# A change to a kernel

A Trainium2 kernel in Tile for eight cores. Each change is traced through the code before it is run; then its result is given, and at the end why.

## The inputs

From the reference program:

~~~python
kernel_name = 'mk_sandwich_d1_jaxref_r4_e464f4'
def setup_float32(seed: int=0):
    np.random.seed(seed)
    _w = jnp.asarray
    def _L0_attn_setup():
        import jax, jax.numpy as jnp
        import numpy as np
        EPS = 1e-06
        N_HEADS = 16
        def _stable_softmax(x):
            x_max = jax.lax.stop_gradient(jnp.max(x, axis=-1, keepdims=True))
            exp_x = jnp.exp(jnp.clip(x - x_max, -50.0, 50.0))
            return exp_x / (jnp.sum(exp_x, axis=-1, keepdims=True) + EPS)
        key = jax.random.key(0)
        k1, k2, k3 = jax.random.split(key, 3)
        B, S, D = (2, 512, 256)
        x = jax.random.normal(k1, (B, S, D), dtype=jnp.float32)
        Wqkv = jax.random.normal(k2, (3 * D, D), dtype=jnp.float32) * 0.02
        Wout = jax.random.normal(k3, (D, D), dtype=jnp.float32) * (0.02 / np.sqrt(2))
        return {'x': x, 'Wqkv': Wqkv, 'Wout': Wout}
    _L0_attn_in = _L0_attn_setup()
    def _L0_ffn_setup():
        import jax, jax.numpy as jnp
        import numpy as np
        D_IN, D_HID = (256, 1024)
        def _ternary(key, shape):
            return jax.random.randint(key, shape, -1, 2).astype(jnp.float32)
        def _tlin(x, w, s):
            return jnp.einsum('bsi,oi->bso', x, w) * s
        key = jax.random.key(0)
        ks = jax.random.split(key, 12)
        inv = lambda fan: 1.0 / np.sqrt(fan).astype(np.float32)
        return {'x': jax.random.normal(ks[0], (4, 512, D_IN), dtype=jnp.float32), 'w1_w': _ternary(ks[1], (D_HID, D_IN)), 'w1_s': jax.random.uniform(ks[2], (D_HID,), dtype=jnp.float32) * inv(D_IN), 'w2_w': _ternary(ks[3], (D_HID, D_IN)), 'w2_s': jax.random.uniform(ks[4], (D_HID,), dtype=jnp.float32) * inv(D_IN), 'h1_w': _ternary(ks[5], (D_HID, D_HID)), 'h1_s': jax.random.uniform(ks[6], (D_HID,), dtype=jnp.float32) * inv(D_HID), 'h2_w': _ternary(ks[7], (D_HID, D_HID)), 'h2_s': jax.random.uniform(ks[8], (D_HID,), dtype=jnp.float32) * inv(D_HID), 'w3_w': _ternary(ks[9], (D_IN, D_HID)), 'w3_s': jax.random.uniform(ks[10], (D_IN,), dtype=jnp.float32) * inv(D_HID)}
    _L0_ffn_in = _L0_ffn_setup()
    _d = {'L0_attn_x': _L0_attn_in['x'], 'L0_attn_Wqkv': _L0_attn_in['Wqkv'], 'L0_attn_Wout': _L0_attn_in['Wout'], 'L0_ffn_w1_w': _L0_ffn_in['w1_w'], 'L0_ffn_w1_s': _L0_ffn_in['w1_s'], 'L0_ffn_w2_w': _L0_ffn_in['w2_w'], 'L0_ffn_w2_s': _L0_ffn_in['w2_s'], 'L0_ffn_h1_w': _L0_ffn_in['h1_w'], 'L0_ffn_h1_s': _L0_ffn_in['h1_s'], 'L0_ffn_h2_w': _L0_ffn_in['h2_w'], 'L0_ffn_h2_s': _L0_ffn_in['h2_s'], 'L0_ffn_w3_w': _L0_ffn_in['w3_w'], 'L0_ffn_w3_s': _L0_ffn_in['w3_s']}
    _x0 = _d['L0_attn_x']
    _d['L0_attn_x'] = jax.random.normal(jax.random.fold_in(jax.random.key(0), 1), (4, 1024, 256), dtype=_x0.dtype)
    del _x0
    return _d
def setup_inputs():
    return {k: jnp.asarray(v).astype(jnp.bfloat16) for k, v in setup_float32(0).items()}
~~~

## The kernel

This version passes the check below.

~~~python
import contextlib
import concourse.bass as bass
import concourse.tile as tile
from concourse import mybir
from concourse.libnrt import PhysicalAddress, get_dma_mask_from_physical, logical_to_physical_core_id
BF = mybir.dt.bfloat16
F32 = mybir.dt.float32
ALU = mybir.AluOpType
ACT = mybir.ActivationFunctionType
PSUM = bass.MemoryType.PSUM
ET = mybir.EngineType
BLOCKS = ((0, 128), (128, 128), (256, 128), (384, 128))
AVN = 2
LAT = {"P": 200, "A": 200, "D": 150, "G": 80}
SWITCH = 1283
class Task:
    def __init__(self, eng, cost, deps, emit, prio, alloc=None, n=0, frees=()):
        self.eng, self.cost, self.deps, self.emit, self.prio = eng, cost, [d for d in deps if d is not None], emit, prio
        self.alloc, self.n, self.frees = alloc, n, frees
        self.end = None
    def ready(self):
        t = 0
        for d in self.deps:
            if d.end is None:
                return None
            same = d.eng == self.eng
            t = max(t, d.end + (0 if same and self.eng in "PA" else 130 if same else LAT[d.eng]))
        return t
class Scheduler:
    def __init__(self, start):
        self.tasks, self.free = [], {e: start for e in "PADG"}
        self.slots = {"s": [start] * 3, "m": [start] * 2}
        self.taken = {"s": 0, "m": 0}
        self.gelu = False
        self.cols = []
    def add(self, *a, **k):
        self.tasks.append(Task(*a, **k))
        return self.tasks[-1]
    def slot_time(self, kind, n):
        w, k = self.slots[kind], self.taken[kind]
        return max(w[(k + i) % len(w)] for i in range(n))
    def run(self):
        todo = {e: [t for t in self.tasks if t.eng == e] for e in "PADG"}
        exps = sum(t.prio == "exp" for t in todo["A"])
        spairs = sum(t.alloc == "s" for t in todo["P"])
        while any(todo.values()):
            best = None
            for e in "PADG":
                cands = []
                for t in todo[e]:
                    r = t.ready()
                    if r is None:
                        continue
                    pool = t.alloc
                    if pool == "m*":
                        pool = "m"
                        if spairs == 0 and self.slot_time("s", t.n) < self.slot_time("m", t.n):
                            pool = "s"
                    if pool:
                        r = max(r, self.slot_time(pool, t.n))
                    cands.append((max(r, self.free[e]), t, pool))
                if not cands:
                    continue
                if e == "A":
                    gel = [c for c in cands if c[1].prio == "gelu"]
                    other = [c for c in cands if c[1].prio != "gelu"]
                    if gel and other and not self.gelu:
                        starving = not any(t.prio >= 100 and t.ready() is not None for t in todo["P"])
                        cands = gel if starving else other
                    elif gel and other:
                        cands = gel
                first = min(c[0] for c in cands)
                pr = lambda c: (c[1].prio if not isinstance(c[1].prio, str) else 0, c[0])
                c = min((c for c in cands if c[0] <= first + (20 if e == "P" else 0)), key=pr)
                if best is None or c[0] < best[0][0]:
                    best = (c, e)
            assert best is not None, "no task can run"
            (start, t, pool), e = best
            if e == "A":
                g = t.prio == "gelu"
                if (g and not self.gelu) or (t.prio == "exp" and self.gelu):
                    start += SWITCH
                    self.gelu = g
                exps -= t.prio == "exp"
            t.end = start + t.cost
            self.free[e] = t.end
            if pool:
                w, k = self.slots[pool], self.taken[pool]
                t.held = [(pool, (k + i) % len(w)) for i in range(t.n)]
                for kind, i in t.held:
                    w[i] = 1 << 60
                self.taken[pool] += t.n
                spairs -= t.alloc == "s"
            t.pool = pool
            for owner, i in t.frees:
                kind, k = owner.held[i]
                self.slots[kind][k] = t.end + LAT[e]
            todo[e].remove(t)
            t.emit()
def input_shard_spec():
    return {"L0_attn_x": (("core_a", "core_b"), None, None)}
def kernel(tc, ins, outs):
    with contextlib.ExitStack() as es:
        Kernel(tc, ins, outs[0], es).run()
class Kernel:
    def __init__(self, tc, ins, out, es):
        self.tc, self.nc, self.ins, self.out, self.es = tc, tc.nc, ins, out, es
        pool = lambda **k: es.enter_context(tc.tile_pool(**k))
        self.cp = pool(name="const", bufs=1)
        self.wk = pool(name="work", bufs=2)
        self.pp = pool(name="pt", bufs=20)
        self.ps_s = pool(name="ps_s", bufs=3, space=PSUM)
        self.ps_m = pool(name="ps_m", bufs=2, space=PSUM)
    def run(self):
        self.loads()
        self.consts()
        self.main()
    def loads(self):
        nc, cp, ins = self.nc, self.cp, self.ins
        x = ins["L0_attn_x"][0, :, :]
        self.xs = xs = cp.tile([128, 8, 256], BF, name="xs")
        xv = x.rearrange("(h i p) d -> p i h d", h=2, p=128)
        for i in range(4):
            (nc.sync if i == 0 else nc.scalar).dma_start(out=xs[:, 2 * i:2 * i + 2, :], in_=xv[:, i, :, :])
        def wT(name, rows, cols):
            t = cp.tile([128, cols // 128, rows], BF, name=name + "T")
            nc.sync.dma_start_transpose(out=t[:], in_=ins[name][:, :])
            return t
        self.wqkvT = wT("L0_attn_Wqkv", 768, 256)
        srow = cp.tile([32, 128], BF, name="srow")
        nc.vector.memset(srow[:], 0.0)
        for i, n in enumerate(("w1", "w2", "h1", "h2")):
            nc.sync.dma_start(out=srow[8 * i:8 * i + 8, :], in_=ins[f"L0_ffn_{n}_s"][:].rearrange("(m p) -> m p", p=128))
        self.srow = srow
        self.s3 = cp.tile([128, 256], BF, name="s3")
        nc.sync.dma_start(out=self.s3[:], in_=ins["L0_ffn_w3_s"][:].unsqueeze(0).to_broadcast([128, 256]))
        self.woT = wT("L0_attn_Wout", 256, 256)
        self.raw = {}
        for n, r, c in (("w1", 1024, 256), ("w2", 1024, 256), ("h1", 1024, 1024), ("h2", 1024, 1024), ("w3", 256, 1024)):
            self.raw[n] = wT(f"L0_ffn_{n}_w", r, c)
        half = nc.sync.partition_id() % 2
        self.xo = []
        for b, (q0, nq) in enumerate(BLOCKS):
            t = cp.tile([128, 256], BF, name=f"xo{b}")
            nc.sync.dma_start(out=t[0:nq, :], in_=x[bass.ds(nc.sync.snap(half * 512 + q0), nq), :])
            self.xo.append(t)
        self.half = nc.tensor.snap(nc.tensor.partition_id() % 2)
    def consts(self):
        nc, cp = self.nc, self.cp
        warm = cp.tile([128, 1], F32, name="warm")
        self.ones = cp.tile([128, 256], BF, name="ones")
        nc.vector.memset(self.ones[:], 1.0)
        self.mhalf = cp.tile([128, 1], F32, name="mhalf")
        nc.gpsimd.memset(self.mhalf[:], -0.5)
        nc.scalar.activation(out=warm[:], in_=self.mhalf[:], func=ACT.Exp)
        self.ident = ident = cp.tile([128, 128], BF, name="ident")
        nc.gpsimd.memset(ident[:], 1.0)
        nc.gpsimd.affine_select(out=ident[:], in_=ident[:], compare_op=ALU.is_equal, fill=0.0, base=0, pattern=[[-1, 128]], channel_multiplier=1)
        msk = cp.tile([128, 4, 2], F32, name="msk")
        nc.gpsimd.memset(msk[:], 1.0)
        nc.gpsimd.affine_select(out=msk[:], in_=msk[:], compare_op=ALU.is_ge, fill=0.0, base=0, pattern=[[-32, 4], [-16, 2]], channel_multiplier=1)
        nc.gpsimd.affine_select(out=msk[:], in_=msk[:], compare_op=ALU.is_ge, fill=0.0, base=15, pattern=[[32, 4], [16, 2]], channel_multiplier=-1)
        self.m2 = m2 = cp.tile([128, 2], F32, name="m2")
        nc.gpsimd.tensor_tensor(out=msk[:, 0:2, :], in0=msk[:, 0:2, :], in1=msk[:, 2:4, :], op=ALU.add)
        nc.gpsimd.tensor_tensor(out=m2[:], in0=msk[:, 0, :], in1=msk[:, 1, :], op=ALU.add)
        self.KT = cp.tile([128, 2, 1024], BF, name="KT")
        self.Qm = cp.tile([128, 2, 2, 512], BF, name="Qm")
        self.V = cp.tile([128, 8, 16, 17], BF, name="V")
        nc.gpsimd.memset(self.V[:, :, :, 16:17], 1.0)
        self.xT = cp.tile([128, 2, 1024], BF, name="xT")
    def s_slot(self):
        return self.ps_s.tile([128, 2, 512], F32, name="s")
    def rstd(self, var, tag):
        n = var.shape[1]
        p = var.shape[0]
        r = self.wk.tile([128, n], F32, name="r" + tag, bufs=4)
        self.nc.vector.tensor_scalar(out=var, in0=var, scalar1=1e-5, scalar2=None, op0=ALU.add)
        self.nc.gpsimd.tensor_tensor(out=r[0:p, :], in0=var, in1=self.mhalf[0:p, :].to_broadcast([p, n]), op=ALU.pow)
        return r[0:p, :]
    def stats(self, src, tag):
        nc, wk = self.nc, self.wk
        p = src.shape[0]
        st = wk.tile([128, 6], F32, name="st" + tag)
        mv = wk.tile([128, 2], F32, name="mv" + tag)
        nc.vector.bn_stats(out=st[0:p, :], in_=src)
        nc.vector.bn_aggr(out=mv[0:p, :], in_=st[0:p, :])
        return mv[0:p, 0:1], self.rstd(mv[0:p, 1:2], tag)
    def p_stats(self, p):
        nc, wk = self.nc, self.wk
        mv = wk.tile([128, 2, 2], F32, name="mv1", bufs=4)
        sts = [wk.tile([128, 6], F32, name=f"st1{h}") for h in range(2)]
        for h in range(2):
            nc.vector.bn_stats(out=sts[h][:], in_=self.xs[:, 2 * p + h, :])
        for h in range(2):
            nc.vector.bn_aggr(out=mv[:, h, :], in_=sts[h][:])
        self.st1[p] = mv, self.rstd(mv[:, :, 1], "1")
    def p_norm(self, p):
        self.p_xn(p)
        self.p_turn(p)
    def p_xn(self, p):
        nc = self.nc
        mv, r = self.st1.pop(p)
        self.xn[p] = xn = self.wk.tile([128, 2, 256], BF, name="xn")
        for h in range(2):
            nc.vector.tensor_scalar(out=xn[:, h, :], in0=self.xs[:, 2 * p + h, :], scalar1=mv[:, h, 0:1], scalar2=r[:, h:h + 1], op0=ALU.subtract, op1=ALU.mult)
    def p_turn(self, p):
        pT = self.m_bank().bitcast(BF)[:, 0:512].rearrange("p (h d t) -> p h d t", h=2, d=2)
        for h in range(2):
            for d in range(2):
                self.nc.tensor.transpose(out=pT[:, h, d, :], in_=self.xn[p][:, h, d * 128:(d + 1) * 128], identity=self.ident[:])
        self.pT[p] = pT
    def xT_of(self, p, d):
        return self.xT[:, d, :].rearrange("p (h t) -> p h t", h=2)[:, :, p * 128:(p + 1) * 128]
    def p_xT(self, p):
        self.nc.vector.tensor_copy(out=self.xT[:].rearrange("p d (h t) -> p h d t", h=2)[:, :, :, p * 128:(p + 1) * 128], in_=self.pT.pop(p))
    def p_k(self, p, bank=None, evac=True):
        nc, W = self.nc, self.wqkvT
        self.pk[p] = pk = (self.m_bank() if bank is None else bank).rearrange("p (g h t) -> p g h t", g=2, h=2)
        for g in range(2):
            for d in range(2):
                nc.tensor.matmul(pk[:, g, :, :], lhsT=W[:, d, 256 + g * 128:256 + (g + 1) * 128], rhs=self.xT_of(p, d), start=d == 0, stop=d == 1)
        if evac:
            self.p_kev(p)
    def p_kev(self, p):
        o = self.KT[:, :, p * 256:(p + 1) * 256].rearrange("p g (h t) -> p g h t", h=2)
        if p == 0:
            self.nc.scalar.copy(out=o, in_=self.pk[p])
        else:
            self.nc.vector.tensor_copy(out=o, in_=self.pk[p])
    def p_q(self, q0, nq, bank=None, evac=True):
        nc, W = self.nc, self.wqkvT
        self.pq[q0] = pq = (self.m_bank() if bank is None else bank)[:, 0:2 * nq].rearrange("p (g t) -> p g t", g=2)
        for d in range(2):
            rhs = self.xT[:, d, bass.ds(self.half * 512 + q0, nq)]
            for g in range(2):
                nc.tensor.matmul(pq[:, g, :], lhsT=W[:, d, g * 128:(g + 1) * 128], rhs=rhs, start=d == 0 and g == 0, stop=d == 1, skip_group_check=True)
        if evac:
            self.p_qev(0)
    def p_qev(self, b):
        q0, nq = BLOCKS[b]
        self.nc.vector.tensor_tensor(out=self.Qm[:, :, :, q0:q0 + nq], in0=self.pq[q0].unsqueeze(2).to_broadcast([128, 2, 2, nq]),
                                     in1=self.m2[:].unsqueeze(1).unsqueeze(3).to_broadcast([128, 2, 2, nq]), op=ALU.mult)
    def p_v(self, p):
        nc = self.nc
        self.pv[p] = pv = self.m_bank().rearrange("p (t h d) -> p t h d", t=2, d=16)
        for h in range(2):
            for d in range(2):
                nc.tensor.matmul(pv[:, h, :, :], lhsT=self.xT[:, d, h * 512 + p * 128:h * 512 + (p + 1) * 128], rhs=self.wqkvT[:, d, 512:768], start=d == 0, stop=d == 1)
    def p_vev(self, p):
        self.nc.vector.tensor_copy(out=self.V[:, 2 * p:2 * p + 2, :, 0:16], in_=self.pv[p])
    def p_scales(self):
        self.psc = self.m_bank().bitcast(BF)[:, 0:32]
        self.nc.tensor.transpose(out=self.psc, in_=self.srow[:], identity=self.ident[0:32, 0:32])
    def p_scev(self):
        nc = self.nc
        nc.vector.tensor_copy(out=self.sc[:], in_=self.psc)
        nc.vector.tensor_scalar(out=self.sc[:, 8:16], in0=self.sc[:, 8:16], scalar1=0.5, scalar2=None, op0=ALU.mult)
    def s_pair(self, t):
        nc = self.nc
        b, kt, nk = self.periods[t]
        q0, nq = BLOCKS[b]
        ss = [self.s_slot(), self.s_slot()]
        for k in range(nk):
            for g in range(2):
                for j in range(4):
                    c = (k * 2 + g) * 2 * nq
                    nc.tensor.matmul(ss[j // 2][:, j % 2, c:c + 2 * nq], lhsT=self.KT[32 * j:32 * j + 32, g, (kt + k) * 128:(kt + k + 1) * 128],
                                     rhs=self.Qm[32 * j:32 * j + 32, g, :, q0:q0 + nq], start=True, stop=True)
        return ss
    def exp_unit(self, s):
        P = self.pp.tile([128, 2, 512], BF, name="P")
        self.nc.scalar.activation(out=P[:].rearrange("p a b -> p (a b)"), in_=s[:].rearrange("p a b -> p (a b)"), func=ACT.Exp, scale=0.25)
        return P
    def attention(self):
        add, nc = self.sch.add, self.nc
        P = {}
        exp_of, av_prev, group = {}, None, []
        for t, (b, kt, nk) in enumerate(self.periods):
            cell = {}
            def s_emit(t=t, cell=cell):
                cell["s"] = self.s_pair(t)
            sp = add("P", 480, self.need(b, kt, nk) + [self.last_s], s_emit, 0, alloc="s", n=2)
            self.last_s = sp
            es = []
            for h in range(2):
                def e_emit(t=t, h=h, cell=cell):
                    P[t, h] = self.exp_unit(cell["s"][h])
                es.append(add("A", 904, [sp, self.last_e], e_emit, "exp", frees=[(sp, h)]))
                self.last_e = es[-1]
            group.append((t, es))
            if len(group) == AVN or kt + nk == 8:
                items, group = group, []
                first = self.periods[items[0][0]][1] == 0
                cell = {}
                def av_emit(items=items, cell=cell):
                    cell["p"] = self.av_mm([(t, [P[t, 0], P[t, 1]]) for t, _ in items])
                deps = [e for _, es in items for e in es] + self.vneed(kt, nk)
                av = add("P", 420 * len(items) * nk, deps + [av_prev], av_emit, 30 if kt + nk < 8 else 5, alloc="m*", n=1)
                def ev_emit(b=b, first=first, cell=cell):
                    self.av_sum(b, first, cell["p"])
                ev = add("D", 350, [av, self.av_ev.get(b)], ev_emit, 1, frees=[(av, 0)])
                self.av_ev[b] = ev
                if kt + nk == 8:
                    self.post(b, ev)
    def av_mm(self, items):
        nc = self.nc
        b, kt0, nk = self.periods[items[0][0]]
        nq = BLOCKS[b][1]
        kts = len(items) * nk
        pa = self.m_bank()[0:nq, 0:272].rearrange("p (h d) -> p h d", d=17)
        first = True
        for t, Ps in items:
            _, kt, nk = self.periods[t]
            for k in range(nk):
                for j in range(4):
                    for g in range(2):
                        for i in range(2):
                            H, c = g * 8 + 2 * j + i, ((k * 2 + g) * 2 + i) * nq
                            nc.tensor.matmul(pa[:, H, :], lhsT=Ps[j // 2][:, j % 2, c:c + nq], rhs=self.V[:, kt + k, H, :],
                                             start=first, stop=kt + k == kt0 + kts - 1 and H == 15, skip_group_check=True)
                            first = False
        return pa
    def av_sum(self, b, first, pa):
        nc, nq = self.nc, BLOCKS[b][1]
        if first:
            self.av[b] = self.wk.tile([128, 16, 17], F32, name="av")[0:nq, :, :]
            nc.vector.tensor_copy(out=self.av[b], in_=pa)
        else:
            nc.vector.tensor_tensor(out=self.av[b], in0=pa, in1=self.av[b], op=ALU.add)
    def post(self, b, ev):
        add, nc, wk = self.sch.add, self.nc, self.wk
        q0, nq = BLOCKS[b]
        c = {}
        def norm():
            av = self.av[b]
            den = wk.tile([128, 16], F32, name="den")[0:nq, :]
            nc.vector.tensor_scalar(out=den, in0=av[:, :, 16], scalar1=1e-6, scalar2=None, op0=ALU.add)
            rden = wk.tile([128, 16], F32, name="rden")[0:nq, :]
            nc.vector.reciprocal(out=rden, in_=den)
            c["o"] = wk.tile([128, 256], BF, name="o")[0:nq, :]
            nc.vector.tensor_tensor(out=c["o"].rearrange("p (h d) -> p h d", d=16), in0=av[:, :, 0:16], in1=rden.unsqueeze(2).to_broadcast([nq, 16, 16]), op=ALU.mult)
        d1 = add("D", 840, [ev], norm, 0)
        def turn(src, dst, dep, bufs):
            def t1():
                c["pT"] = self.m_bank().bitcast(BF)[:, 0:2 * nq].rearrange("p (d t) -> p d t", d=2)
                for d in range(2):
                    nc.tensor.transpose(out=c["pT"][:, d, :], in_=c[src][:, d * 128:(d + 1) * 128], identity=self.ident[0:nq, 0:nq])
            p = add("P", 140, [dep], t1, 1, alloc="m*", n=1)
            def t2():
                c[dst] = wk.tile([128, 2, 128], BF, name=dst, bufs=bufs)[:, :, 0:nq]
                nc.vector.tensor_copy(out=c[dst], in_=c["pT"])
            return add("D", 200, [p], t2, 0, frees=[(p, 0)])
        d2 = turn("o", "oT", d1, 2)
        def proj():
            c["pa"] = self.m_bank()[0:nq, 0:256]
            for d in range(2):
                nc.tensor.matmul(c["pa"], lhsT=c["oT"][:, d, :], rhs=self.woT[:, d, :], start=d == 0, stop=d == 1)
        p2 = add("P", 262, [d2], proj, 1, alloc="m*", n=1)
        def evac():
            c["t"] = wk.tile([128, 256], F32, name="t2")[0:nq, :]
            nc.vector.tensor_copy(out=c["t"], in_=c["pa"])
        d3 = add("D", 331, [p2], evac, 0, frees=[(p2, 0)])
        def st2():
            c["s2"] = self.stats(c["t"], "2")
        d4 = add("D", 740, [d3], st2, 0)
        g4 = add("G", 660, [d4], lambda: None, 0)
        def resid():
            mu, r = c["s2"]
            nc.vector.tensor_scalar(out=c["t"], in0=c["t"], scalar1=mu, scalar2=r, op0=ALU.subtract, op1=ALU.mult)
            c["x1"] = wk.tile([128, 256], F32, name="x1", bufs=4)[0:nq, :]
            nc.vector.tensor_tensor(out=c["x1"], in0=c["t"], in1=self.xo[b][0:nq, :], op=ALU.add)
            c["s3"] = self.stats(c["x1"], "3")
        d5 = add("D", 1650, [g4], resid, 0)
        g5 = add("G", 660, [d5], lambda: None, 0)
        def ln():
            mu, r = c["s3"]
            c["xn"] = wk.tile([128, 256], BF, name="xn3")[0:nq, :]
            nc.vector.tensor_scalar(out=c["xn"], in0=c["x1"], scalar1=mu, scalar2=r, op0=ALU.subtract, op1=ALU.mult)
        d6 = add("D", 323, [g5], ln, 0)
        d7 = turn("xn", "x1T", d6, 4)
        self.ffn(b, c, d7)
    def ffn(self, b, c, x1t):
        add, nc, wk, R = self.sch.add, self.nc, self.wk, self.raw
        q0, nq = BLOCKS[b]
        last = b == len(BLOCKS) - 1
        base = 100 + 10 * b
        ns = 66 if nq == 128 else 35
        ev = lambda n: round((n * nq + 62) / 0.96)
        view = lambda p, m: p[:, 0:m * nq].rearrange("p (m t) -> p m t", t=nq)
        scale = lambda i, m0, m: self.sc[:, 8 * i + m0:8 * i + m0 + m].unsqueeze(2).to_broadcast([128, m, nq])
        sc12 = self.sc[:, 0:16].rearrange("p (w m) -> p w m", w=2)
        hs = []
        def tiles():
            c["hT"] = wk.tile([128, 8, 128], BF, name="hT")[:, :, 0:nq]
            c["z"] = wk.tile([128, 2, 8, 128], F32, name="z")[:, :, :, 0:nq]
            c["th"] = wk.tile([128, 8, 128], F32, name="th")[:, :, 0:nq]
        zs = []
        for q in range(4):
            def mm(q=q):
                if q == 0:
                    tiles()
                c["p", q] = view(self.m_bank(), 4).rearrange("p (w m) t -> p w m t", w=2)
                for w, Wt in enumerate((R["w1"], R["w2"])):
                    for mi in range(2):
                        m = q * 2 + mi
                        for d in range(2):
                            nc.tensor.matmul(c["p", q][:, w, mi, :], lhsT=Wt[:, d, m * 128:(m + 1) * 128], rhs=c["x1T"][:, d, :], start=d == 0, stop=d == 1)
            p = add("P", 8 * ns, [x1t], mm, base, alloc="m*", n=1)
            def evac(q=q):
                m = slice(q * 2, q * 2 + 2)
                nc.vector.tensor_tensor(out=c["z"][:, :, m, :], in0=c["p", q], in1=sc12[:, :, m].unsqueeze(3).to_broadcast([128, 2, 2, nq]), op=ALU.mult)
            zs.append(add("D", ev(4), [p], evac, 2, frees=[(p, 0)]))
            step = 1 if last else 2
            if (q + 1) % step == 0:
                m0, m1 = (q + 1 - step) * 2, (q + 1) * 2
                def tanh(m0=m0, m1=m1):
                    nc.scalar.activation(out=c["th"][:, m0:m1, :], in_=c["z"][:, 0, m0:m1, :], func=ACT.Tanh, scale=0.5)
                def mul(m0=m0, m1=m1):
                    nc.vector.tensor_tensor(out=c["z"][:, 1, m0:m1, :], in0=c["z"][:, 0, m0:m1, :], in1=c["z"][:, 1, m0:m1, :], op=ALU.mult)
                def gate(m0=m0, m1=m1):
                    nc.vector.scalar_tensor_tensor(out=c["hT"][:, m0:m1, :], in0=c["th"][:, m0:m1, :], scalar=1.0, in1=c["z"][:, 1, m0:m1, :], op0=ALU.add, op1=ALU.mult)
                a = add("A", round((m1 - m0) * nq * 0.833 + 93), zs[-step:], tanh, -1)
                d = add("D", ev(m1 - m0), zs[-step:], mul, 3)
                hs.append(add("D", ev(m1 - m0), [a, d], gate, 3))
        cur, cdeps = "hT", hs
        for li, Wt in enumerate((R["h1"], R["h2"])):
            key, pre = f"g{li}", f"pre{li}"
            def out_tiles(key=key, pre=pre):
                c[key] = wk.tile([128, 8, 128], BF, name=key)[:, :, 0:nq]
                c[pre] = wk.tile([128, 8, 128], F32, name=pre)[:, :, 0:nq]
            evs = []
            if last:
                prev = None
                for kq in range(4):
                    def mm(kq=kq, Wt=Wt, cur=cur, li=li, out_tiles=out_tiles):
                        if kq == 0:
                            out_tiles()
                            c["b", li] = [view(self.m_bank(), 4) for _ in range(2)]
                        for k in (2 * kq, 2 * kq + 1):
                            for m in range(8):
                                nc.tensor.matmul(c["b", li][m // 4][:, m % 4, :], lhsT=Wt[:, k, m * 128:(m + 1) * 128], rhs=c[cur][:, k, :],
                                                 start=k == 0 and m % 4 == 0, stop=k == 7, skip_group_check=True)
                    prev = add("P", 16 * ns, [cdeps[kq], prev], mm, base, **(dict(alloc="m*", n=2) if kq == 0 else {}))
                    if kq == 0:
                        owner = prev
                for q in range(4):
                    def evac(q=q, li=li, pre=pre):
                        m = 2 * q
                        nc.vector.tensor_tensor(out=c[pre][:, m:m + 2, :], in0=c["b", li][q // 2][:, m % 4:m % 4 + 2, :], in1=scale(2 + li, m, 2), op=ALU.mult)
                    evs.append([add("D", ev(2), [prev], evac, 2, frees=[(owner, q // 2)] if q % 2 else ())])
            else:
                for m2 in range(4):
                    def mm(m2=m2, Wt=Wt, cur=cur, out_tiles=out_tiles):
                        if m2 == 0:
                            out_tiles()
                        c["p", m2] = p = view(self.m_bank(), 2)
                        for m in range(2):
                            mm_ = m2 * 2 + m
                            for k in range(8):
                                nc.tensor.matmul(p[:, m, :], lhsT=Wt[:, k, mm_ * 128:(mm_ + 1) * 128], rhs=c[cur][:, k, :], start=k == 0, stop=k == 7)
                    p = add("P", 16 * ns, cdeps, mm, base + 1 + li, alloc="m*", n=1)
                    def evac(m2=m2, li=li, pre=pre):
                        nc.vector.tensor_tensor(out=c[pre][:, m2 * 2:m2 * 2 + 2, :], in0=c["p", m2], in1=scale(2 + li, m2 * 2, 2), op=ALU.mult)
                    evs.append(add("D", ev(2), [p], evac, 2, frees=[(p, 0)]))
                evs = [evs]
            cdeps = []
            n = len(evs)
            for i, e in enumerate(evs):
                def gelu(i=i, n=n, key=key, pre=pre):
                    m = slice(i * 8 // n, (i + 1) * 8 // n)
                    nc.scalar.activation(out=c[key][:, m, :], in_=c[pre][:, m, :], func=ACT.Gelu)
                cdeps.append(add("A", round(8 // n * nq * 0.833 + 93), e, gelu, "gelu"))
            cur = key
        def out():
            c["py"] = self.m_bank()[0:nq, 0:256]
            for k in range(8):
                nc.tensor.matmul(c["py"], lhsT=c[cur][:, k, :], rhs=R["w3"][:, k, :], start=k == 0, stop=k == 7)
        p = add("P", 1050, cdeps, out, base + 3, alloc="m*", n=1)
        def evac():
            c["t4"] = wk.tile([128, 256], F32, name="t4")[0:nq, :]
            nc.vector.tensor_tensor(out=c["t4"], in0=c["py"], in1=self.s3[0:nq, :], op=ALU.mult)
        d = add("D", 331, [p], evac, 0, frees=[(p, 0)])
        def st4():
            c["s4"] = self.stats(c["t4"], "4")
        d = add("D", 740, [d], st4, 4)
        g = add("G", 660, [d], lambda: None, 0)
        def fin():
            mu, r = c["s4"]
            nc.vector.tensor_scalar(out=c["t4"], in0=c["t4"], scalar1=mu, scalar2=r, op0=ALU.subtract, op1=ALU.mult)
            f = self.cp.tile([128, 256], BF, name=f"fin{b}")
            nc.vector.tensor_tensor(out=f[0:nq, :], in0=c["t4"], in1=c["x1"], op=ALU.add)
            self.send(b, f)
        add("D", 790, [g], fin, 4)
    def m_bank(self):
        if self.sch.pool == "s":
            return self.s_slot()[:, 0, :]
        return self.ps_m.tile([128, 512], F32, name="pm")[:]
    def main(self):
        nc = self.nc
        self.every = self.cp.tile([128, len(BLOCKS), 7, 256], BF, name="every")
        self.periods = [(b, kt, 128 // nq) for b, (_, nq) in enumerate(BLOCKS) for kt in range(0, 8, 128 // nq)]
        self.st1, self.pT, self.av, self.av_ev = {}, {}, {}, {}
        self.xn, self.pk, self.pq, self.pv = {}, {}, {}, {}
        self.cc = None
        self.last_s = self.last_e = None
        self.sch = sch = Scheduler(0)
        sch.pool = "m"
        warm = self.s_slot()
        def fill(k):
            for _ in range(k):
                nc.tensor.matmul(warm[:, 0, 0:256], lhsT=self.ones[:, 0:128], rhs=self.ones[:], start=True, stop=True)
        fill(16)
        self.p_stats(0)
        self.p_norm(0)
        self.p_stats(1)
        fill(5)
        self.p_xT(0)
        self.p_stats(2)
        self.p_k(0, self.s_slot()[:, 0, :])
        self.p_q(0, 128, self.s_slot()[:, 0, :])
        fill(4)
        self.p_norm(1)
        fill(4)
        self.p_xT(1)
        self.p_stats(3)
        nc.gpsimd.memset(self.every[:], 0.0)
        add = sch.add
        xts = {0: None, 1: None}
        self.kdone, self.vdone, self.qdone = {0: None}, {}, {0: None}
        for p in range(1, 4):
            if p > 1:
                xn = add("D", 512, [], lambda p=p: self.p_xn(p), 0)
                tt = add("P", 270, [xn], lambda p=p: self.p_turn(p), 2, alloc="m", n=1)
                xts[p] = add("D", 331, [tt], lambda p=p: self.p_xT(p), 0, frees=[(tt, 0)])
            k = add("P", 525, [xts[p]], lambda p=p: self.p_k(p, evac=False), 3, alloc="m", n=1)
            self.kdone[p] = add("D", 598, [k], lambda p=p: self.p_kev(p), 0, frees=[(k, 0)])
        for p in range(4):
            v = add("P", 525, [xts[p]], lambda p=p: self.p_v(p), 4 + p, alloc="m", n=1)
            self.vdone[p] = add("D", 598, [v], lambda p=p: self.p_vev(p), 0, frees=[(v, 0)])
        for b in range(1, len(BLOCKS)):
            q = add("P", 370, [xts[3], self.vdone[3]], lambda b=b: self.p_q(*BLOCKS[b], evac=False), 8 + b, alloc="m", n=1)
            self.qdone[b] = add("D", 602, [q], lambda b=b: self.p_qev(b), 1, frees=[(q, 0)])
        sc = add("P", 20, [self.vdone[3]], self.p_scales, 9, alloc="m", n=1)
        add("D", 300, [sc], self.p_scev, 1, frees=[(sc, 0)])
        self.sc = self.cp.tile([128, 32], F32, name="sc")
        self.attention()
        for t in sch.tasks:
            if t.alloc:
                t.emit = (lambda f=t.emit, t=t: (setattr(sch, "pool", t.pool), f()))
        sch.run()
    def need(self, b, kt, nk):
        return [self.kdone[(kt + nk - 1) // 2], self.qdone[b]]
    def vneed(self, kt, nk):
        return [self.vdone[(kt + nk - 1) // 2]]
    def send(self, b, fin):
        tc, nc, every = self.tc, self.nc, self.every
        if self.cc is None:
            self.cc = self.es.enter_context(tc.collective(replica_groups=[list(range(8))], shared_outs=[every[:]], sems=len(BLOCKS)))
            self.cc.wait_entry_barrier(synchronizes=[every[:]])
        cc = self.cc
        q0, nq = BLOCKS[b]
        for arm in tc.SwitchCoreId([ET.Pool], n=256):
            rank = arm.logical % 8
            chip = [logical_to_physical_core_id(arm.logical - rank + r, arm.node_id_4, trn_type="TRN2") for r in range(8)]
            if rank == 0:
                total = sum(get_dma_mask_from_physical(p, chip[0]).bit_count() for p in chip[1:])
                cc.wait_inc(cc.sems[b], total, acquire=[every[:, b, :, :]])
            else:
                to = PhysicalAddress.from_phys(chip[0])
                cc.remote_dma(every[0:nq, b, rank - 1, :], fin[0:nq, :], remote_sem=cc.sems[b], pid=to.pnc, routing_id=to.rid,
                              dma_engine_mask=get_dma_mask_from_physical(chip[rank], chip[0]))
        rows = self.out[:, :, :].flatten_outer_dims().rearrange("(r q) d -> q r d", r=8)[q0:q0 + nq, :, :]
        nc.scalar.dma_start(out=rows[:, 0, :], in_=fin[0:nq, :])
        nc.sync.dma_start(out=rows[:, 1:8, :], in_=every[0:nq, b, :, :])
~~~

## The check

Each version is built for the chip and then run in the instruction-level simulator with its race detector on. The run must end, and the outputs must be finite and agree with the reference within bounds. A version can fail by a data race, a semaphore race, a deadlock, NaN or inf, wrong values, a read of memory that it has not written, or a refusal by the build. The simulator fills memory that was never written with NaN and refuses most reads of bytes that still belong to an earlier tile. Tile gives a tile its slot at its first write; tiles of one tag take their slots in the order in which the code first writes them, while other ready work may be reordered; a deadlock over slots is found when the kernel is built. The race detector takes semaphore waits and drains, with what follows from them, as order. Queue order serves between TensorE's matmuls and transposes, except in the row-tile case below; on another engine it does not order a compute instruction's write after an earlier compute instruction's read, whatever the distance. It also counts as data races, when nothing orders them, two engines on one PSUM bank and 32-partition quadrant, reads included; two matmuls from different row tiles of one tiling mode into one bank and quadrant; and two Pool instructions in which different Q7 cores both read or both write the same 16 partitions, the cores being counted from each operand's start partition. A wait on an engine's compute instruction covers its earlier compute instructions. Most reads of SBUF or PSUM bytes last written under another tensor's name are refused, padding included.

## Change 1, to the kernel above

~~~diff
--- before.py
+++ after.py
@@ -113,7 +113,8 @@
         self.ps_m = pool(name="ps_m", bufs=2, space=PSUM)
     def run(self):
         self.loads()
-        self.consts()
+        with self.tc.manual_schedule(engines={ET.PE, ET.Activation, ET.DVE, ET.Pool}):
+            self.consts()
         self.main()
     def loads(self):
         nc, cp, ins = self.nc, self.cp, self.ins
@@ -166,7 +167,6 @@
         self.KT = cp.tile([128, 2, 1024], BF, name="KT")
         self.Qm = cp.tile([128, 2, 2, 512], BF, name="Qm")
         self.V = cp.tile([128, 8, 16, 17], BF, name="V")
-        nc.gpsimd.memset(self.V[:, :, :, 16:17], 1.0)
         self.xT = cp.tile([128, 2, 1024], BF, name="xT")
     def s_slot(self):
         return self.ps_s.tile([128, 2, 512], F32, name="s")
@@ -509,21 +509,21 @@
         def fill(k):
             for _ in range(k):
                 nc.tensor.matmul(warm[:, 0, 0:256], lhsT=self.ones[:, 0:128], rhs=self.ones[:], start=True, stop=True)
-        fill(16)
-        self.p_stats(0)
-        self.p_norm(0)
-        self.p_stats(1)
-        fill(5)
-        self.p_xT(0)
-        self.p_stats(2)
-        self.p_k(0, self.s_slot()[:, 0, :])
-        self.p_q(0, 128, self.s_slot()[:, 0, :])
-        fill(4)
-        self.p_norm(1)
-        fill(4)
-        self.p_xT(1)
-        self.p_stats(3)
-        nc.gpsimd.memset(self.every[:], 0.0)
+        with self.tc.manual_schedule(engines={ET.PE, ET.Activation, ET.DVE, ET.Pool}):
+            fill(18)
+            self.p_stats(0)
+            self.p_stats(1)
+            self.p_norm(0)
+            fill(2)
+            self.p_xT(0)
+            self.p_q(0, 128, self.s_slot()[:, 0, :])
+            self.p_k(0, self.s_slot()[:, 0, :])
+            self.p_norm(1)
+            self.p_stats(2)
+            self.p_xT(1)
+            self.p_stats(3)
+            nc.gpsimd.memset(self.V[:, :, :, 16:17], 1.0)
+            nc.gpsimd.memset(self.every[:].rearrange("p b r d -> p (b r d)").bitcast(F32), 0.0)
         add = sch.add
         xts = {0: None, 1: None}
         self.kdone, self.vdone, self.qdone = {0: None}, {}, {0: None}
~~~

### Trace

1. The hunks, in order.
 - `run`: `self.consts()` is traced inside `self.tc.manual_schedule(engines={ET.PE, ET.Activation, ET.DVE, ET.Pool})`.
 - `consts`: the Pool memset of `self.V[:, :, :, 16:17]` is removed.
 - `main`: the prologue goes into a second such block. The fills go from 16, 5, 4, 4 to 18, 2. `p_stats(1)` moves before `p_norm(0)`, `p_stats(2)` after `p_norm(1)`, and `p_q(0)` before `p_k(0)`. The V memset reappears near the end, and the `every` memset is written through a float32 view. Tags touched: `s`, `pm`, `xn`, `mv1`, `st10`, `st11`, `r1`; buffers: `V`, `every`, `KT`, `Qm`, `xT`.

2. The implementation of `manual_schedule` is not among the printed lines. Its name and argument indicate that the four engines keep the traced order, while semaphores still come from the tile accesses. The question is then whether the traced order can be executed on every engine.

3. `consts` in traced order.
 - DVE: memset of `ones`.
 - Pool: memset of `mhalf`. ScalarE: `activation(out=warm[:], in_=self.mhalf[:])`, whose input is written one line earlier.
 - Pool: memset and `affine_select` on `ident`, then three instructions on `msk`, then the two adds ending in `m2`. Each `affine_select` and each add reads what an earlier line wrote.
 - All operands start at partition 0 and cover 128 partitions, so Q7 core k serves partitions 16k to 16k+15 in each. No two cores meet on the same partitions.
 - The `const` tiles have one buffer and distinct names, so no slot is waited for. The ScalarE loads of `xs` were traced earlier and depend on nothing in this block.

4. Slots of `s` (3 slots of 128 x 2 x 512 float32, 4096 bytes, two banks each). First writes: `warm` at `fill(18)` takes the first, `p_q` the second, `p_k` the third. With two `pm` banks that makes 6 + 2 = 8 banks. `s_slot()` for `p_q` is called before that for `p_k`, and the first matmuls come in the same order, so call order and write order agree. The last use of `warm` is now `fill(2)`, before `p_xT(0)`. The first `s_pair` needs two slots: one freed by `warm`, one by the evacuation of `p_q`. Both are earlier in traced order, so no cycle can form.

5. Slots of `pm`. `p_turn(0)` takes one and `p_xT(0)` reads it; `p_turn(1)` takes the other and `p_xT(1)` reads it. `sch.pool = "m"` is set before the block, so `m_bank()` gives `ps_m`. The next user, in `sch.run()`, waits for a release by `p_xT(0)`, which is traced already.

6. Slots of the statistics tiles, since two statistics now come before the first normalisation.
 - `mv1` has `bufs=4` and `r1` has `bufs=4`. There are exactly four calls, p = 0, 1, 2, 3, so none reuses a slot even though 2 and 3 stay live until `p_xn(2)` and `p_xn(3)`.
 - `st10` and `st11` have two slots each. Calls 0 and 1 fill them. Call 2 reuses the slot of call 0, last read by that call's `bn_aggr`, earlier on DVE. Call 3 reuses the slot of call 1.
 - Would this in-order reuse be an unordered write after read? Queue order alone would not do on DVE, but the slots are pool tiles: a release depending on all accessors precedes reuse, and the waits come from it.
 - `xn` has two slots: calls 0 and 1 take them, and `p_xn(2)` waits for the transposes of `p_turn(0)`.

7. In-order walk over the engines.
 - DVE: stats 0 (including the epsilon add), stats 1, xn 0, `p_xT(0)`, `p_qev(0)`, xn 1, stats 2, `p_xT(1)`, stats 3. `p_xn(0)` waits for Pool's pow 0. Pool has pow 0 and pow 1 behind `consts`; pow 0 needs only stats 0, and pow 1 only stats 1, which DVE has passed.
 - PE: 18 fills, four transposes for p = 0, 2 fills, the q matmuls, the k matmuls, four transposes for p = 1. The q matmuls wait for `p_xT(0)` on DVE, which needs only the transposes ahead of them.
 - `p_qev(0)` holds DVE before xn 1, and the transposes of p = 1 wait for xn 1. The q matmuls precede those transposes on PE and need only `p_xT(0)` and the DMA for `wqkvT`.
 - ScalarE: the warm Exp, then `scalar.copy` of `pk[0]`. It waits for the k matmuls, and nothing here needs a later ScalarE instruction.
 - Every wait points backwards in traced order, so the walk ends.

8. Does the q/k swap change data? `p_xT(0)` writes columns 0:128 and 512:640 of `xT` for both d. `p_q(0, 128)` reads `half * 512` onward for 128 columns, which is 0:128 or 512:640, all written. `p_k(0)` reads both ranges. `self.pq[0]` is set before `p_qev(0)`, and `m2` comes from `consts`. The q group uses `start` only at d = 0, g = 0, and its columns are 0:128 and 128:256 of its own bank; g = 1 finds cleared bits and overwrites. `p_k` has another slot, thus another bank. It starts g = 0, finishes d = 0 and 1, then starts g = 1: no open group is cleared.

9. Bank sharing between engines. DVE reads the `p_q` bank while PE writes the `p_k` bank; ScalarE reads `p_k` while PE writes a `pm` bank. These are distinct banks, so the PSUM collision rule in the Trainium skill's "PSUM — Partial Sum Buffer" is not met. Fills write only `warm`, which nobody reads, on one engine and one row tile.

10. The V memset. The ones column 16 is read by `av_mm` through `self.V[:, kt + k, H, :]`, traced in `sch.run()` after the block. The writer is now traced late but still before the first `av_emit`. `p_vev` writes columns 0:16 only, also afterwards. The read is of a tracked tile, so PE waits for Pool. The strided bf16 memset has the same operands as the removed one.

11. The `every` memset. Bytes per partition: 4 x 7 x 256 x 2 = 14336, and as float32 3584 elements. The dimensions b, r, d are contiguous, so they merge into one with step 1, and its length 7168 is even. Float32 zero is the same bytes as bf16 zero. The destination is SBUF, legal for Pool, and the tile begins on an allocator boundary that is a multiple of 4. The view keeps the same tensor, so no other name owns the bytes.
 Could a remote write arrive before the memset lands? `tc.collective(..., shared_outs=[every[:]])` in the first `send` names the whole tile and is traced later, so the zeroing precedes this core's entry.

12. Removed fills: does anything depend on their number? They only write `warm`. Eighteen plus two are repeated overwrites with `start=True`, with no reader. `warm` is no longer held across `p_k`, which only frees its slot sooner.

13. Weighing. No value changes, each slot count holds, and no wait points forward in the fixed order. The riskiest new access is the float32 view of `every`; the contiguous 14336-byte row and the later `tc.collective` with `shared_outs=[every[:]]` close it. Next is the in-order reuse of `st10`/`st11`, closed by tile releases. What remains is the unseen handling of `manual_schedule`. The forecast is a pass.

Verdict before the run: it passes the check (chance of passing: 87 in 100).

### Result

The version passed the check.

## Why change 1 passed

A near version read memory that it had not written, or went out of bounds:

~~~text
concourse.bass_interp.WorkerFailure: Worker process crashed during simulation: 2 (exit code 1), 3 (exit code 1), 4 (exit code 1), 5 (exit code 1), 6 (exit code 1), 7 (exit code 1), 8 (exit code 1)
Worker 2 raised RuntimeError: Attempt to read data for sbuf tensor every_171 (id: 30) accessed memory that's uninitialized
(The other workers' errors are in this exception's `raised`, and on stderr.)
~~~

From that version to this one:

~~~diff
--- before.py
+++ after.py
@@ -524,4 +524,5 @@
             self.p_stats(3)
             nc.gpsimd.memset(self.V[:, :, :, 16:17], 1.0)
+            nc.gpsimd.memset(self.every[:].rearrange("p b r d -> p (b r d)").bitcast(F32), 0.0)
         add = sch.add
         xts = {0: None, 1: None}
~~~

The change could most easily have broken at `every`. In `send`, the `cc.remote_dma` calls write only into rank 0's tile, since their target is `chip[0]`. Yet every core then runs `nc.sync.dma_start(out=rows[:, 1:8, :], in_=every[0:nq, b, :, :])`. On ranks 1 to 7 nothing but the Pool memset ever writes those bytes. The rule, from the check, is that a read of never-written memory, such as this DMA's, can fail a version.

The near version differs by exactly that memset line. Its run reports `every_171` uninitialized in worker 2, and workers 2 to 8 crash: seven of eight, likely ranks 1 to 7. Worker 1 is not in the list. That fits rank 0, whose seven slots are all filled by peers and whose read waits for them through `acquire=[every[:, b, :, :]]`.

The float32 form covers the same 4 x 7 x 256 x 2 = 14336 bytes per partition on all 128 partitions, so it replaces `nc.gpsimd.memset(self.every[:], 0.0)` in full. It is traced before the first `send`, where the opening of `tc.collective` with `shared_outs=[every[:]]` keeps peers' writes behind it. The reordered prologue also holds: each wait in it points to earlier traced work, and 3 two-bank slots plus 2 banks make 8.

The trace in hindsight. Step 11 decides the case: it shows that the view covers the whole tile and that the opening of the collective comes later. It omits why the zeroing is needed, namely that ranks 1 to 7 send out `every` although no peer writes it there. Step 2, and with it the in-order walk of step 7, guesses at `manual_schedule`, whose code is not printed. The run settles that this block builds and ends, and that the reused `st10`/`st11` slots raise no race.

To carry over. When a change moves or rewrites the memset of a gather buffer, list for each rank who writes the bytes that its own output DMA reads. A rank that only sends may depend on the memset alone, so check that the new form covers every byte and precedes the opening of the collective.
